# A change to a kernel

A Trainium2 kernel in raw Bass. Each change is traced through the code before it is run; then its result is given, and at the end why.

## The inputs

From the reference program:

~~~python
kernel_name = 'mk_cond_resid_d2_seqx_r2_08221c'
_drawn_inputs = setup_inputs
def setup_inputs(seed: int=0):
    np.random.seed(seed)
    _w = jnp.asarray
    def _rec_inputs():
        import jax
        import jax.numpy as jnp
        _rk = jax.random.key(seed)
        x = -0.0003929 + 0.9999 * jax.random.normal(jax.random.fold_in(_rk, 1), (4, 1024, 1024), jnp.float32)
        _lenS = 1024 - jax.random.randint(jax.random.fold_in(_rk, 7), (4,), 0, max(1, 1024 // 4) + 1, jnp.int32)
        _lenS2 = 1024 - jax.random.randint(jax.random.fold_in(_rk, 8), (4,), 0, max(1, 1024 // 4) + 1, jnp.int32)
        cond_2048 = 0.00782532 + 1.00527 * jax.random.normal(jax.random.fold_in(_rk, 11), (4, 1024), jnp.float32)
        return (x, cond_2048)
    x, cond_2048 = _rec_inputs()
    def _L0_cond_setup():
        import jax, jax.numpy as jnp
        import numpy as np
        HEADS = 16
        EPS = 1e-06
        def _rms_norm(x, g):
            xf = x.astype(jnp.float32)
            y = xf * jax.lax.rsqrt(jnp.mean(xf * xf, axis=-1, keepdims=True) + EPS)
            return y.astype(x.dtype) * g
        key = jax.random.key(seed)
        ks = jax.random.split(key, 6)
        b, n, dim, emb_dim = (4, 1024, 1024, 1024)
        d_head = dim // HEADS
        return {'x': jax.random.normal(ks[0], (b, n, dim), jnp.float32), 'emb': jax.random.normal(ks[1], (b, 1, emb_dim), jnp.float32), 'W_emb': jax.random.normal(ks[2], (emb_dim, 2 * dim), jnp.float32) * emb_dim ** (-0.5), 'b_emb': jnp.zeros((2 * dim,), jnp.float32), 'g_norm': jnp.ones((dim,), jnp.float32), 'W_qkv': jax.random.normal(ks[3], (dim, 3 * dim), jnp.float32) * dim ** (-0.5), 'g_q': jnp.ones((d_head,), jnp.float32), 'g_k': jnp.ones((d_head,), jnp.float32), 'W_out': jax.random.normal(ks[4], (dim, dim), jnp.float32) * dim ** (-0.5)}
    _L0_cond_all = _L0_cond_setup()
    _L0_cond_in = {k: v for k, v in _L0_cond_all.items() if k in ('W_emb', 'b_emb', 'g_norm', 'W_qkv', 'g_q', 'g_k', 'W_out')}
    del _L0_cond_all
    def _L1_cond_setup():
        import jax, jax.numpy as jnp
        import numpy as np
        key = jax.random.key(seed)
        k1, k2, k3 = jax.random.split(key, 3)
        B, L, D, K = (4, 2048, 1024, 4)
        x = jax.random.normal(k1, (B, L, D), dtype=jnp.float32)
        w = jax.random.normal(k2, (K, 1, D), dtype=jnp.float32) * 0.1
        b = jax.random.normal(k3, (D,), dtype=jnp.float32) * 0.1
        return {'x': x, 'w': w, 'b': b}
    _L1_cond_all = _L1_cond_setup()
    _L1_cond_in = {k: v for k, v in _L1_cond_all.items() if k in ('b',)}
    del _L1_cond_all
    return {'x': x, 'cond_2048': cond_2048, 'L0_cond_W_emb': _L0_cond_in['W_emb'], 'L0_cond_b_emb': _L0_cond_in['b_emb'], 'L0_cond_g_norm': _L0_cond_in['g_norm'], 'L0_cond_W_qkv': _L0_cond_in['W_qkv'], 'L0_cond_g_q': _L0_cond_in['g_q'], 'L0_cond_g_k': _L0_cond_in['g_k'], 'L0_cond_W_out': _L0_cond_in['W_out'], 'L1_cond_b': _L1_cond_in['b']}
def setup_inputs(seed=0):
    import zlib
    import numpy as np
    out = dict(_drawn_inputs(seed))
    spreads = {'L0_cond_b_emb': (0.0, 0.1),
     'L0_cond_g_norm': (1.0, 0.578),
     'L0_cond_g_q': (1.0, 0.6),
     'L0_cond_g_k': (1.0, 0.6)}
    factors = {}
    for name, (base, spread) in spreads.items():
        noise = np.random.default_rng([zlib.crc32(name.encode()), seed]).standard_normal(out[name].shape)
        drawn = base * np.exp(spread * noise) if base else spread * noise
        out[name] = jnp.asarray(drawn.astype(out[name].dtype))
    for name, factor in factors.items():
        out[name] = (out[name] * factor).astype(out[name].dtype)
    return out
~~~

## The kernel

This version passes the check below. Parts that the changes do not touch are left out, as marked.

~~~python
from contextlib import ExitStack
import numpy as np
import concourse.bass as bass
from concourse import mybir
P = 128
F32 = mybir.dt.float32
F16 = mybir.dt.float16
U32 = mybir.dt.uint32
I32 = mybir.dt.int32
ALU = mybir.AluOpType
ACT = mybir.ActivationFunctionType
AX = mybir.AxisListType
RMAX = bass.bass_isa.ReduceOp.max
EPS = 1e-6
DH = 64
# ... lines 16 to 18 left out
QKV_DOWN = 2.0 ** -16
QK_UP = 64.0
P_SHIFT = 12 * float(np.log(2.0))
EXPONENT = 0x7F800000
TINY = 1e-30
def need(eng, sem, count):
    if isinstance(count, int) and count <= 0:
        return
    eng.wait_ge(sem, count)
def dims(x, W_qkv):
    B, N, D = x.shape
# ... lines 30 to 32 left out
def bass_cond_attention_conv(nc, x, cond, W_emb, b_emb, g_norm, W_qkv, g_q, g_k, W_out, b_conv, out):
    B, N, D, K = dims(x, W_qkv)
    U = B * K
    with ExitStack() as ctx:
        def sb(name, shape, dt):
            return ctx.enter_context(nc.sbuf_tensor(name, shape, dt))
        const = dict(
            eye32=sb("eye32", [P, P], F32), eye16=sb("eye16", [P, P], F16),
# ... lines 41 to 47 stand in the diff
            l_scale=sb("l_scale", [P, 1], F32),
            taps=sb("taps", [P, B, K], F32), conv_b=sb("conv_b", [P, K], F32),
            power=sb("power", [P, 4 * K], F32),
        )
        w_dram = nc.dram_tensor("w_dram", [K, P, K, 2, 6 * DH], F16, kind="Internal").ap()
        xn_dram = nc.dram_tensor("xn_dram", [U - K, P, K * 2 * P], F16, kind="Internal").ap()
        o_dram = nc.dram_tensor("o_dram", [B * (K // 2) * K, P, 4 * P], F16, kind="Internal").ap()
# ... lines 55 to 57 left out
def prepare(nc, const, w_dram, mod_dram, x, cond, W_emb, b_emb, g_norm, W_qkv, g_q, g_k, W_out, b_conv):
    B, N, D, K = dims(x, W_qkv)
# ... lines 60 to 62 left out
    with ExitStack() as ctx:
        def sb(name, shape, dt):
            return ctx.enter_context(nc.sbuf_tensor(name, shape, dt))
        def psum(name, shape, dt):
            return ctx.enter_context(nc.psum_tensor(name, shape, dt))
        def sem(name):
            return ctx.enter_context(nc.semaphore(name))
# ... lines 70 to 136 left out
        def _(sp):
# ... lines 138 to 141 left out
            sp.dma_start(gq[:, 0, :], g_q.rearrange("(a d) -> a d", a=1).to_broadcast([P, DH])).then_inc(g_in, 16)
            sp.dma_start(gq[:, 1, :], g_k.rearrange("(a d) -> a d", a=1).to_broadcast([P, DH])).then_inc(g_in, 16)
# ... lines 144 to 160 left out
        def _(pool):
            nc.gpsimd.memset(const["eye32"][:], 0.0).then_inc(eye, 1)
# ... lines 163 to 169 left out
            nc.gpsimd.tensor_copy(const["eye16"][:], const["eye32"][:]).then_inc(eyed, 1)
# ... lines 171 to 175 left out
        def _(act):
            act.wait_ge(wo_scaled, 1)
            for c in range(K):
                nc.scalar.activation(const["wo"][:, c, 0, :], wo_raw[:, c, :], ACT.Copy,
                                     scale=wo_top[:, 3:4]).then_inc(wo_hi, 1)
            for c in range(K):
# ... lines 182 to 184 left out
                for j in range(3):
                    nc.scalar.activation(by_head(c, 0, j), raw_by_head(c, j), ACT.Copy,
                                         scale=wq_inv[:, c:c + 1]).then_inc(wq_hi, 1)
            act.wait_ge(emb_mm, K)
            nc.scalar.activation(ss_row[:], ps_row[:], ACT.Copy).then_inc(emb_row, 1)
        @block.tensor
        def _(pe):
            pe.wait_ge(small_in, 64)
            pe.wait_ge(eyed, 1)
            nc.tensor.transpose(ps_s[:, 0:rows], small[:], const["eye32"][0:rows, 0:rows]).then_inc(small_t, 1)
            pe.wait_ge(small_c, 1)
            cT = smallT[:, 0:B * K].rearrange("p (b c) -> p c b", c=K)
            for c in range(K):
                pe.wait_ge(emb_in[c % 2], 16 * (c // 2 + 1))
                for n in range(NE):
                    last = nc.tensor.matmul(ps_row[:, n * 512:(n + 1) * 512], cT[:, c, :],
                                            emb_w[:, c % 2, n * 512:(n + 1) * 512], start=(c == 0), stop=(c == K - 1))
                last.then_inc(emb_mm, 1)
            pe.wait_ge(emb_row, 1)
            for m in range(2 * K):
                last = nc.tensor.transpose(ps_t[:, m * B:(m + 1) * B], ss_row[:, m * P:(m + 1) * P],
                                           const["eye32"][0:B, 0:B])
            last.then_inc(emb_t, 1)
            pe.wait_ge(mod_done, 1)
            nc.tensor.transpose(ps_s[0:B * 2 * K, 0:P], wide[:].rearrange("p b i k -> p (b i k)"),
                                const["eye32"][:]).then_inc(mod_t, 1)
        @block.vector
        def _(v):
            steps = [0]
            def step(ins):
                steps[0] += 1
                ins.then_inc(dve, 1)
                v.wait_ge(dve, steps[0])
            def power_of_two(out, in_):
                step(nc.vector.tensor_scalar(in_, in_, TINY, None, ALU.max))
                step(nc.vector.tensor_scalar(out.bitcast(U32), in_.bitcast(U32), EXPONENT, None, ALU.bitwise_and))
# ... lines 221 to 223 left out
            step(nc.vector.tensor_tensor(const["g_qk"][:], gq[:, 0, :], gq[:, 1, :], ALU.mult))
            step(nc.vector.tensor_reduce(gmax[:, 0:1], const["g_qk"][:], axis=AX.X, op=ALU.max,
                                         apply_absolute_value=True))
            power_of_two(gmax[:, 1:2], gmax[:, 0:1])
            step(nc.vector.reciprocal(gmax[:, 2:3], gmax[:, 1:2]))
# ... lines 229 to 238 stand in the diff
                                             const["eye32"][:], ALU.add))
                step(nc.vector.tensor_reduce(wo_max[:, c:c + 1], wo_raw[:, c, :], axis=AX.X, op=ALU.max,
# ... lines 241 to 244 left out
            step(nc.vector.reciprocal(wo_top[:, 3:4], wo_top[:, 2:3]))
            nc.vector.tensor_scalar(wo_top[:, 3:4], wo_top[:, 3:4], W_UP, None, ALU.mult).then_inc(wo_scaled, 1)
# ... lines 247 to 251 left out
            for c in range(K):
# ... lines 253 to 257 left out
                nc.vector.tensor_scalar(wq_inv[:, c:c + 1], wq_inv[:, c:c + 1], W_UP, None,
                                        ALU.mult).then_inc(wq_scaled, 1)
                v.wait_ge(wq_scaled, c + 1)
                for j in range(3):
                    v.wait_ge(wq_hi, 3 * c + j + 1)
                    for h in range(2):
                        last = nc.vector.scalar_tensor_tensor(
# ... lines 265 to 267 left out
                last.then_inc(wq_lo, 1)
# ... lines 269 to 307 left out
            step(nc.vector.reciprocal(const["back"][:], const["y_scale"][:]))
            step(nc.vector.tensor_copy(const["taps"][:], smallT[:, 0:B * K].rearrange("p (b c) -> p b c", c=K)))
            step(nc.vector.tensor_scalar(const["taps"][:, B - 1, :], const["taps"][:, B - 1, :], 1.0, None, ALU.add))
            step(nc.vector.tensor_copy(const["conv_b"][:], smallT[:, row_cb:rows]))
def main(nc, const, w_dram, mod_dram, xn_dram, o_dram, x, W_qkv, out):
    B, N, D, K = dims(x, W_qkv)
    U = B * K
    NS = 2 * K
    HN = N // 2
    KH = K // 2
    NG = K // 2
# ... lines 319 to 325 stand in the diff
        def sb(name, shape, dt):
            return ctx.enter_context(nc.sbuf_tensor(name, shape, dt))
        def psum(name, shape, dt):
            return ctx.enter_context(nc.psum_tensor(name, shape, dt))
        def sem(name):
            return ctx.enter_context(nc.semaphore(name))
        w_sb = sb("w_sb", [P, K, 2, 6 * DH], F16)
        xn_sb = sb("xn_sb", [P, K, 2 * K, P], F16)
        stage = sb("stage", [P, 2, 2 * KH, 3 * DH], F32)
        x_in = sb("x_in", [P, D], F32)
        qk_pair = sb("qk_pair", [P, 2, 2, KH, 2 * DH], F16)
        stack = sb("stack", [P, 2, 4, N], F16)
        v_pair = sb("v_pair", [P, 2, 2 * K, 2 * DH], F16)
# ... lines 339 to 349 stand in the diff
        eye_x = sb("eye_x", [P, P], F32)
        one = sb("one", [P, 1], F32)
        y_now = sb("y_now", [P, 2], F32)
        yT = sb("yT", [P, 4, H + QG], F32)
        ends = sb("ends", [P, K, H], F32)
        acc = sb("acc", [P, 4, QG], F32)
        pair = sb("pair", [P, 2, D], F16)
        pairT = sb("pairT", [P, 2 * K, P], F16)
        rows = sb("rows", [P, 2, D], F32)
        neg = sb("neg", [P, NS], F32)
        bias = sb("bias", [P, NS], F32)
        total = sb("total", [P, 2 * NS], F32)
        ms = sb("ms", [P, 4 * KH], F32)
        rs = sb("rs", [P, 4 * KH], F32)
        msx = sb("msx", [P, 4, 3], F32)
        scores = psum("scores", [P, 2, N], F32)
        values = psum("values", [P, 512], F32)
        proj = psum("proj", [P, 2, 512], F32)
        misc = psum("misc", [P, 512], F32)
        gate = sem("gate")
        w_in = [sem(f"w_in{i}") for i in range(4)]
        xn_in = [sem(f"xn_in{i}") for i in range(K)]
# ... lines 372 to 398 left out
        max_done = sem("max_done")
        bias_done = sem("bias_done")
        exp_done = sem("exp_done")
        hi_done = sem("hi_done")
        lo_done = sem("lo_done")
# ... lines 404 to 416 stand in the diff
        oT_ld = sem("oT_ld")
        last_oT_ld = [sem(f"last_oT_ld{i}") for i in range(NG)]
# ... lines 419 to 439 left out
        def in_units(unit, eng, load_rows=None):
            for u in range(U):
                if load_rows and u % K == 0 and u // K + 1 < B:
                    load_rows(u // K + 1)
                unit(u, u % 2, qkv=u + 1 < U, xs=u + K < U, outs=u >= K, fins=u > K)
        last_oT = [xn_sb[:, 2 * i:2 * i + 2].rearrange("p a c n -> p (a c n)").rearrange(
            "p (c s n) -> p c s n", c=K, s=2) for i in range(NG)]
        last_xr = [w_sb[:].rearrange("p c s n -> p (c s n)").bitcast(F32)[:, i * D:(i + 1) * D].rearrange(
            "p (a n) -> p a n", a=2) for i in range(3)]
# ... lines 449 to 455 stand in the diff
            return NS * u + s
        def static(u):
            return isinstance(u, int)
        @block.sync
        def _(sp):
            def passed():
                sp.sem_inc(gate, 1)
            def load_rows(b):
                need(sp, x_mod, K * b)
                sp.dma_start(rows[:].rearrange("p i n -> p (i n)"),
                             mod_dram[b].rearrange("(a i) k p -> a (i k p)", a=1).to_broadcast([P, 2 * D])
# ... lines 467 to 502 left out
            def transpose_p(u, s):
                sp.wait_ge(lo_done, slot(u, s) + 1)
# ... lines 505 to 509 left out
            def store_o(u, g):
                sp.wait_ge(o_low, NG * u + g + 1)
                passed()
                sp.dma_start(o_dram[bass.ds((u // K) * (NG * K) + g * K + u % K, 1)].rearrange("a p n -> (a p) n"),
                             oT_pair[:].rearrange("p s n -> p (s n)")).then_inc(o_st, 16)
            def load_oT(T):
                need(sp, op_mm, 2 * T)
                passed()
                sp.wait_ge(o_st, 16 * (NG * (T + K - 1) + 2))
# ... lines 519 to 533 left out
            def unit(u, par, qkv, xs, outs, fins):
# ... lines 535 to 538 left out
                begun = not (static(u) and u == 0)
# ... lines 540 to 600 left out
            def load_last_oT(g):
                sp.wait_ge(o_st, 16 * (NG * (U - 1) + g + 1))
# ... lines 603 to 631 left out
        def _(pe):
            def score(u, p, par):
# ... lines 634 to 639 left out
                for i, j in ((0, 2), (0, 3), (1, 2)):
                    for n in range(2):
                        for h in range(2):
                            rows_ = slice(DH * h, DH * h + DH)
                            last = nc.tensor.matmul(scores[:, h, n * HN:(n + 1) * HN],
# ... lines 645 to 647 left out
                            if i == 1 and n == 1:
                                last.then_inc(qk_done, 1)
# ... lines 650 to 656 stand in the diff
                        pe.wait_ge(pT_in[4 * (g % 2) + i], 16 * (2 * u + g // 2 + 1))
                for c in range(part * KH, (part + 1) * KH):
                    for i, j in ((0, 0), (1, 0), (0, 1)):
                        for h in range(2):
                            first = 4 * (g % 2) + h
                            last = nc.tensor.matmul(
                                values[DH * h:DH * h + DH, 0:QG].rearrange("p (a n) -> p a n", a=2),
                                v_pair[:, par, 2 * c + h, DH * i:DH * i + DH],
                                pT[:, first:first + 3:2, j * K + c, :],
# ... lines 666 to 681 stand in the diff
                    if t == 0:
                        need(pe, h_ev, 3 * w)
# ... lines 684 to 687 left out
                for c in range(2 * q0, 2 * q1):
                    if t == 0 and c % 2 == 0:
                        pe.wait_ge(w_in[c // 2], 16 * (w + 1))
                    for i, j in ((0, 0), (0, 1), (1, 0)):
                        last = nc.tensor.matmul(proj[:, t % 2, 0:6 * DH], xn_sb[:, t, i * K + c, :], w_sb[:, c, j, :],
                                                start=(c == 0 and i == j == 0), stop=(c == K - 1 and i == 1))
                if q1 == 4:
                    last.then_inc(qkv_mm, 1)
            def stacks(w, hf, j, bank, free):
# ... lines 697 to 700 left out
                for a in range(2):
                    for t in range(KH):
                        last = nc.tensor.transpose(f16_bank[:, a, t * P:(t + 1) * P], qk_pair[:, j, a, t, :],
                                                   const["eye16"][:])
                last.then_inc(h_tr, 1)
            def out_product(T, par, hh, i, oT_, xr_, free):
# ... lines 707 to 715 left out
                for a in range(2):
                    last = nc.tensor.matmul(dst[:, a * P:(a + 1) * P], xr_[:, a, (2 * hh + i) * P:(2 * hh + i + 1) * P],
                                            eye_x[:], start=False, stop=(a == 1))
                if i == 1:
                    last.then_inc(op_mm, 1)
            def out_transposes(T, hh, free):
                pe.wait_ge(cv, 16 * T + 8 * (hh + 1))
                need(pe, *free)
                for a in range(2):
                    for i in range(2):
                        last = nc.tensor.transpose(misc[:, (2 * a + i) * P:(2 * a + i + 1) * P],
                                                   acc[:, 2 * hh + i, a * P:(a + 1) * P], const["eye32"][:])
                last.then_inc(f_tr, 1)
            def unit(u, par, qkv, xs, outs, fins):
                w, T = u + 1, u - K
                begun = not (static(u) and u == 0)
                for p in range(K):
                    score(u, p, par)
                    if p % 2 == 0 and p >= 4:
# ... lines 735 to 744 stand in the diff
                    if qkv:
                        for t, q0, q1 in quarters[p]:
                            project(w, t, q0, q1, T - 1 if fins else None)
                    if outs and p >= 5:
                        free0 = ((oT_ld, 8 * (T - par) + 16), (xr_ld, 16 * (T + 1)), (eye_done, T - par + 2),
                                 (qkv_ev, K * w + 7) if qkv else (y_ev, 2 * T - 1))
                        free1 = ((h_ev, 3 * w + 2) if qkv else (y_ev, 2 * T),)
# ... lines 752 to 765 left out
                    elif p == 1 and begun:
                        attend(u - 1, 3, 1 - par, 0)
                    if qkv and not outs and p == 5:
# ... lines 769 to 773 left out
            stacks(0, 0, 1, proj[:, 1, :], (qkv_ev, K))
            stacks(0, 1, 1, misc[:], (h_ev, 1))
# ... lines 776 to 782 stand in the diff
                T = U - K + i
# ... lines 784 to 791 left out
        @block.scalar
# ... lines 793 to 810 stand in the diff
                if t % KH == 0:
                    need(act, h_lo, 2 * (w - 1) + hf + 1)
                    need(act, v_lo, 2 * (w - 1) + hf + 1)
                nc.scalar.activation(stage[:, hf, 2 * (t % KH):2 * (t % KH) + 2, :],
                                     proj[:, t % 2, 0:6 * DH].rearrange("p (h n) -> p h n", h=2), ACT.Copy,
                                     scale=QKV_DOWN).then_inc(qkv_ev, 1)
            def squares(w, hf, free):
# ... lines 818 to 820 left out
                nc.scalar.activation(square[:].rearrange("p (t n) -> p t n", n=2 * DH),
                                     stage[:, hf, :, 0:2 * DH], ACT.Square).then_inc(h_sq, 1)
            def high_halves(w, hf):
                act.wait_ge(h_n, 2 * (2 * w + hf) + 2)
                need(act, h_tr, 4 * w + 2 * hf)
                for j in range(2):
                    last = nc.scalar.activation(
                        qk_pair[:, j, 0].rearrange("p t (h d) -> p (t h) d", d=DH),
                        stage[:, hf, :, j * DH:(j + 1) * DH], ACT.Copy)
                last.then_inc(h_hi, 1)
            def high_values(w, par, hf):
                act.wait_ge(qkv_ev, K * w + (hf + 1) * KH)
                need(act, pv_done, NG * (w - 1))
                nc.scalar.activation(v_pair[:, par, 2 * KH * hf:2 * KH * (hf + 1), 0:DH],
                                     stage[:, hf, :, 2 * DH:3 * DH], ACT.Copy).then_inc(v_hi, 1)
            def read_stacks(w, par, hf, j, count, bank, done=h_ev):
                act.wait_ge(h_tr, 4 * w + count + 1)
                nc.scalar.activation(stack[:, par, 2 * j:2 * j + 2, hf * HN:(hf + 1) * HN],
                                     bank.bitcast(F16).rearrange("p (a n) -> p a n", a=2),
                                     ACT.Copy).then_inc(done, 1)
# ... lines 841 to 846 left out
            def x_high(v, buffer, pair_, free):
# ... lines 848 to 869 stand in the diff
                nc.scalar.activation(eye_x[:], const["eye32"][:], ACT.Copy,
                                     scale=y_now[:, 1:2]).then_inc(eye_done, 2)
            def read_y(T, scales, hh):
# ... lines 873 to 875 left out
                nc.scalar.activation(yT[:, 2 * hh:2 * hh + 2, H:H + QG],
                                     proj[:, hh, :].rearrange("p (m n) -> p m n", m=2), ACT.Copy,
                                     scale=y_now[:, 0:1]).then_inc(y_ev, 1)
            def read_out(T, hh):
                act.wait_ge(f_tr, 2 * T + hh + 1)
                nc.scalar.activation(fin(hh), misc[:], ACT.Copy).then_inc(f_ev, 1)
            def unit(u, par, qkv, xs, outs, fins):
# ... lines 883 to 892 stand in the diff
                        if xs:
                            x_square(v, par, 2, x_in[:], (x_ld, 16 * (u + 1)), pair[:, 1], (xT_in, 16 * u))
                    if p == 1 and qkv:
                        read_projection(w, 1)
                    if p == 2 and qkv:
                        read_projection(w, 2)
                    if p == 3 and qkv:
                        read_projection(w, 4)
                    if p == 5:
                        if qkv:
# ... lines 903 to 906 left out
                    if p == 6:
                        if outs:
                            read_y(T, T - par + 2, 0)
                        if qkv:
                            read_stacks(w, 1 - par, 0, 0, 0, misc[:])
                            read_stacks(w, 1 - par, 0, 1, 1, proj[:, 1, :])
                        if qkv and outs:
                            high_halves(w, 1)
                    if qkv and outs and p == 7:
                        read_stacks(w, 1 - par, 1, 1, 2, misc[:], k_ev)
# ... lines 917 to 933 stand in the diff
                        read_projection(w, 0)
                    if p == 1 and xs:
                        x_high(v, x_in[:], pair, (xT_in, 16 * u))
                    if p == 2:
                        if fins:
                            read_out(T - 1, 0)
                        if qkv:
                            read_projection(w, 3)
                            squares(w, 0, (x_lo, v + 1) if xs else (h_ss, 2 * w))
                    if p == 3 and qkv:
# ... lines 944 to 974 left out
            read_stacks(0, 0, 1, 0, 3, proj[:, 0, :])
# ... lines 976 to 986 stand in the diff
                for hh in range(2):
# ... lines 988 to 992 left out
        def _(pool):
            def half_power(w, hf):
                pool.wait_ge(h_ms, 2 * w + hf + 1)
                need(pool, h_n, 2 * (2 * w + hf))
                nc.gpsimd.tensor_tensor(rs[:], ms[:], const["power"][:, 0:4 * KH], ALU.pow).then_inc(h_pw, 1)
            def half_low(w, hf):
                pool.wait_ge(h_hi, 2 * w + hf + 1)
                for j in range(2):
                    last = nc.gpsimd.tensor_tensor(
# ... lines 1002 to 1004 left out
                last.then_inc(h_lo, 1)
            def low_values(w, par, hf):
                pool.wait_ge(v_hi, 2 * w + hf + 1)
                vp = v_pair[:, par, 2 * KH * hf:2 * KH * (hf + 1), :]
                nc.gpsimd.tensor_tensor(vp[:, :, DH:2 * DH], stage[:, hf, :, 2 * DH:3 * DH], vp[:, :, 0:DH],
                                        ALU.subtract).then_inc(v_lo, 1)
# ... lines 1011 to 1014 left out
                                        ALU.pow).then_inc(x_pw, 1)
# ... lines 1016 to 1049 stand in the diff
                if v < K:
                    x_power(v, v % 4, 4)
            for hf in range(2):
                half_power(0, hf)
# ... lines 1054 to 1077 stand in the diff
                                      misc[:].bitcast(F16).rearrange("p (a n) -> p a n", a=2)).then_inc(k_ev, 1)
            def sums(w, hf):
                n = 2 * w + hf
                dve.wait_ge(h_sq, n + 1)
                nc.vector.tensor_reduce(ms[:], square[:].rearrange("p (t d) -> p t d", d=DH), axis=AX.X,
                                        op=ALU.add).then_inc(h_ss, 1)
                dve.wait_ge(h_ss, n + 1)
                nc.vector.tensor_scalar(ms[:], ms[:], 1.0 / (DH * QK_UP ** 2), const["eps_u"][:, bass.ds(w, 1)],
                                        ALU.mult, ALU.add).then_inc(h_ms, 1)
            def normalise(w, hf):
# ... lines 1088 to 1091 left out
                nc.vector.tensor_tensor(qk_, qk_, r_, ALU.mult).then_inc(h_n, 1)
# ... lines 1093 to 1095 left out
                nc.vector.tensor_tensor(q_, q_, g_, ALU.mult).then_inc(h_n, 1)
            def x_mean(v, i, ring):
                dve.wait_ge(x_sq, v + 1)
                need(dve, x_pw, v - ring + 1)
                nc.vector.tensor_scalar(msx[:, i, 1:2], msx[:, i, 0:1], 1.0 / D, EPS, ALU.mult,
                                        ALU.add).then_inc(x_ms, 1)
            def x_multiply(v, i, buffer):
                dve.wait_ge(x_pw, v + 1)
                dve.wait_ge(rows_in, 16 * (v // K) + 16)
                nc.vector.scalar_tensor_tensor(out=buffer, in0=buffer, scalar=msx[:, i, 2:3], in1=rows[:, 0],
                                               op0=ALU.mult, op1=ALU.mult).then_inc(x_mul, 1)
# ... lines 1107 to 1131 stand in the diff
                for i, name in enumerate(("y_scale", "back")):
                    nc.vector.tensor_scalar(y_now[:, i:i + 1], one[:], const[name][:, bass.ds(T, 1)], None,
                                            ALU.mult).then_inc(y_set, 1)
            def convolve(T, par, hh, i):
# ... lines 1136 to 1141 left out
                nc.vector.tensor_scalar(yT[:, m, 0:H], ends[:, c, :], const["carry"][:, bass.ds(T, 1)], None,
                                        ALU.mult).then_inc(halo, 1)
                for k in range(TAPS - 1, -1, -1):
                    if k == TAPS - 1:
                        nc.vector.tensor_scalar(acc[:, m, :], yT[:, m, k:k + QG], const["taps"][:, k, c:c + 1],
                                                const["conv_b"][:, c:c + 1], ALU.mult, ALU.add).then_inc(cv, 1)
                        dve.wait_ge(halo, 2 * n + 1)
                        nc.vector.tensor_copy(ends[:, c, :], yT[:, m, QG:QG + H]).then_inc(halo, 1)
                        dve.wait_ge(halo, 2 * n + 2)
                    else:
                        dve.wait_ge(cv, 4 * n + TAPS - 1 - k)
                        nc.vector.scalar_tensor_tensor(out=acc[:, m, :], in0=yT[:, m, k:k + QG],
                                                       scalar=const["taps"][:, k, c:c + 1], in1=acc[:, m, :],
                                                       op0=ALU.mult, op1=ALU.add).then_inc(cv, 1)
            def unit(u, par, qkv, xs, outs, fins):
                w, v, T = u + 1, u + K, u - K
                begun = not (static(u) and u == 0)
# ... lines 1159 to 1176 stand in the diff
                        if fins:
                            convolve(T - 1, 1 - par, 1, 0)
                    if p == 3 and fins:
                        convolve(T - 1, 1 - par, 1, 1)
                    if p == 4 and qkv:
                        normalise(w, 0)
                    if p == 5 and qkv:
                        sums(w, 1)
                    if p == 6 and qkv and not outs:
                        normalise(w, 1)
                    if p == 7 and outs:
# ... lines 1188 to 1197 stand in the diff
                        x_multiply(v, par, x_in[:])
                    if p == 3 and qkv:
                        sums(w, 0)
                    if p == 5 and qkv and outs:
# ... lines 1202 to 1206 left out
            for v in range(K):
                x_mean(v, v % 4, 4)
                x_multiply(v, v % 4, first_x[v])
                x_shift(v, first_x[v])
            for hf in range(2):
# ... lines 1212 to 1224 stand in the diff
                        convolve(T, T % 2, hh, i)
_INS = ["x", "cond_2048", "L0_cond_W_emb", "L0_cond_b_emb", "L0_cond_g_norm", "L0_cond_W_qkv",
# ... lines 1227 to 1242 left out
~~~

## The check

Each version is built for the chip and then run in the instruction-level simulator with its race detector on. The run must end, and the outputs must be finite and agree with the reference within bounds. A version can fail by a data race, a semaphore race, a deadlock, NaN or inf, wrong values, a read of memory that it has not written, or a refusal by the build. The simulator fills memory that was never written with NaN and refuses most reads of bytes that still belong to an earlier tile.

## Change 1, to the kernel above

~~~diff
--- before.py
+++ after.py
@@ -41,7 +41,6 @@
             wo=sb("wo", [P, K, 2, D], F16),
             eps_u=sb("eps_u", [P, U], F32),
             back=sb("back", [P, U], F32),
-            sel=sb("sel", [4, 2 * DH], F16),
             y_scale=sb("y_scale", [P, U], F32),
             carry=sb("carry", [P, U], F32),
             g_qk=sb("g_qk", [P, DH], F32),
@@ -229,10 +228,6 @@
             step(nc.vector.tensor_scalar(const["g_qk"][:], const["g_qk"][:], gmax[:, 2:3], None, ALU.mult))
             step(nc.vector.tensor_scalar(const["l_scale"][:], gmax[:, 1:2], DH ** -0.5 / QK_UP ** 2, None, ALU.mult))
             v.wait_ge(eyed, 1)
-            step(nc.vector.tensor_tensor(
-                const["sel"][:].rearrange("p (h d) -> p h d", d=DH),
-                const["eye32"][0:4, 0:2].rearrange("p (h a) -> p h a", a=1).to_broadcast([4, 2, DH]),
-                const["eye32"][0:4, 2:4].rearrange("p (h a) -> p h a", a=1).to_broadcast([4, 2, DH]), ALU.add))
             for c in range(K):
                 v.wait_ge(wo_in[c % 2], 16 * (c // 2 + 1))
                 step(nc.vector.tensor_tensor(wo_raw[:, c, c * P:(c + 1) * P], wo_raw[:, c, c * P:(c + 1) * P],
@@ -319,7 +314,7 @@
     QG = 2 * P
     TAPS = B
     H = TAPS - 1
-    INV_UP = 2.0 ** 22
+    PROB_UP = 2.0 ** 15
     x_t = x.rearrange("b n d -> (b n) d")
     out_t = out.rearrange("b n d -> (b n) d")
     with ExitStack() as ctx:
@@ -339,11 +334,7 @@
         prob = sb("prob", [P, 2, N], F32)
         p_pair = sb("p_pair", [P, 4, 2, N], F16)
         pT = sb("pT", [P, 8, 2 * K, P], F16)
-        inv = sb("inv", [P, 2, 4], F32)
-        inv_pair = sb("inv_pair", [P, 2, 2, 4], F16)
-        inv_row = sb("inv_row", [4, QG], F16)
-        inv_all = sb("inv_all", [P, QG], F32)
-        oT = sb("oT", [P, QG], F32)
+        inv = sb("inv", [P, 2, 2], F32)
         oT_pair = sb("oT_pair", [P, 2, QG], F16)
         oT_in = sb("oT_in", [P, K, 2, QG], F16)
         xr = sb("xr", [P, 2, HN], F32)
@@ -404,13 +395,7 @@
         pT_in = [sem(f"pT_in{i}") for i in range(8)]
         pv_done = sem("pv_done")
         inv_rc = sem("inv_rc")
-        inv_hi = sem("inv_hi")
         inv_done = sem("inv_done")
-        inv_tr = sem("inv_tr")
-        inv_ev = sem("inv_ev")
-        all_mm = sem("all_mm")
-        all_ev = sem("all_ev")
-        o_done = sem("o_done")
         o_hi = sem("o_hi")
         o_low = sem("o_low")
         o_st = sem("o_st")
@@ -449,7 +434,6 @@
         first_x = [pT[:, i].rearrange("p c n -> p (c n)").bitcast(F32) for i in range(K)]
         first_pair = [p_pair[:, i] for i in range(4)]
         square = x_in
-        inv_bank = values[0:4, QG:QG + P].bitcast(F16)
         def fin(hh):
             return acc[:, 2 * hh:2 * hh + 2, :].rearrange("p m n -> p (m n)")
         def slot(u, s):
@@ -650,7 +634,7 @@
             def attend(u, g, par, part):
                 n = NG * u + g
                 if part == 0:
-                    pe.wait_ge(inv_ev, n + 1)
+                    need(pe, o_low, n)
                     if g == 0:
                         pe.wait_ge(v_lo, 2 * u + 2)
                     for i in range(4):
@@ -666,16 +650,6 @@
                                 start=(c == 0 and i == j == 0), stop=(c == K - 1 and j == 1))
                 if part == 1:
                     last.then_inc(pv_done, 1)
-                    nc.tensor.matmul(values[:, QG:2 * QG], const["sel"][:], inv_row[:],
-                                     start=True, stop=True).then_inc(all_mm, 1)
-            def inverses(u, g):
-                n = NG * u + g
-                pe.wait_ge(inv_done, n + 1)
-                need(pe, o_done, n)
-                for a in range(2):
-                    last = nc.tensor.transpose(inv_bank[:, a * P:(a + 1) * P], inv_pair[:, g % 2, a, :],
-                                               const["eye16"][:])
-                last.then_inc(inv_tr, 1)
             def project(w, t, q0, q1, fins=None):
                 if q0 == 0:
                     need(pe, qkv_ev, K * w + t - 1)
@@ -735,10 +709,6 @@
                         attend(u, (p - 4) // 2, par, 1)
                     elif p % 2 == 0 and begun:
                         attend(u - 1, 2 + p // 2, 1 - par, 1)
-                    if p % 2 == 1 and p >= 3:
-                        inverses(u, (p - 3) // 2)
-                    elif p == 1 and begun:
-                        inverses(u - 1, 3)
                     if qkv and p == 7:
                         stacks(w, 1, 1, misc[:], (h_ev, 3 * w + 1))
                         stacks(w, 1, 0, proj[:, 0, :], (y_ev, 2 * T + 1) if outs else (qkv_ev, K * w + 7))
@@ -776,7 +746,6 @@
             stacks(0, 1, 0, proj[:, 0, :], (qkv_ev, K - 1))
             in_units(unit, pe)
             attend(U - 1, 2, 1, 1)
-            inverses(U - 1, 3)
             attend(U - 1, 3, 1, 0)
             attend(U - 1, 3, 1, 1)
             for i in range(K):
@@ -793,18 +762,22 @@
         def _(act):
             def exponent(u, p, h, par):
                 s = 2 * p + h
+                act.wait_ge(max_done, slot(u, s) + 1)
+                nc.scalar.activation(bias[:, s:s + 1], neg[:, s:s + 1], ACT.Copy,
+                                     scale=const["l_scale"][:, 0:1]).then_inc(bias_done, 1)
+                need(act, lo_done, slot(u, s) - 1)
                 act.wait_ge(bias_done, slot(u, s) + 1)
-                need(act, lo_done, slot(u, s) - 1)
-                if s % 4 == 0:
-                    need(act, inv_done, NG * u + s // 4 - 7)
+                if h == 0:
+                    need(act, inv_done, slot(u, s) - 2 * NS + 2)
                 nc.scalar.activation(prob[:, h, :], scores[:, h, :], ACT.Exp, bias=bias[:, s:s + 1],
                                      scale=const["l_scale"][:, 0:1],
                                      accum_out=total[:, par * NS + s:par * NS + s + 1]).then_inc(exp_done, 1)
             def high(u, p, h):
                 s = 2 * p + h
-                act.wait_ge(exp_done, slot(u, s) + 1)
+                act.wait_ge(inv_done, slot(u, s) + 1)
                 need(act, pT_in[(s + 4) % 8], 16 * (2 * u + (s + 4) // 8))
-                nc.scalar.activation(p_pair[:, s % 4, 0, :], prob[:, h, :], ACT.Copy).then_inc(hi_done, 1)
+                nc.scalar.activation(p_pair[:, s % 4, 0, :], prob[:, h, :], ACT.Copy,
+                                     scale=inv[:, p % 2, h:h + 1]).then_inc(hi_done, 1)
             def read_projection(w, t):
                 hf = t // KH
                 act.wait_ge(qkv_mm, K * w + t + 1)
@@ -848,22 +821,12 @@
                 act.wait_ge(x_mod, v + 1)
                 need(act, *free)
                 nc.scalar.activation(pair_[:, 0], buffer, ACT.Copy).then_inc(x_hi, 1)
-            def inverse_rows(u, g):
-                n = NG * u + g
-                act.wait_ge(inv_tr, n + 1)
-                need(act, all_mm, n)
-                nc.scalar.activation(inv_row[:], inv_bank, ACT.Copy).then_inc(inv_ev, 1)
-            def read_inverses(u, g):
-                n = NG * u + g
-                act.wait_ge(all_mm, n + 1)
-                need(act, o_done, n)
-                nc.scalar.activation(inv_all[:], values[:, QG:2 * QG], ACT.Copy,
-                                     scale=1.0 / INV_UP).then_inc(all_ev, 1)
             def o_high(u, g):
                 n = NG * u + g
-                act.wait_ge(o_done, n + 1)
+                act.wait_ge(pv_done, n + 1)
                 need(act, o_st, 16 * n)
-                nc.scalar.activation(oT_pair[:, 0], oT[:], ACT.Copy).then_inc(o_hi, 1)
+                nc.scalar.activation(oT_pair[:, 0], values[:, 0:QG], ACT.Copy,
+                                     scale=1.0 / PROB_UP).then_inc(o_hi, 1)
             def scaled_eye(T):
                 act.wait_ge(y_set, T + 2)
                 need(act, op_mm, 2 * T)
@@ -883,10 +846,6 @@
                 w, v, T = u + 1, u + K, u - K
                 begun = not (static(u) and u == 0)
                 for p in range(K):
-                    if p % 2 == 1 and p >= 3:
-                        inverse_rows(u, (p - 3) // 2)
-                    elif p == 1 and begun:
-                        inverse_rows(u - 1, 3)
                     if p == 0:
                         if fins:
                             read_y(T - 1, T + par, 1)
@@ -917,17 +876,13 @@
                     exponent(u, p, 0, par)
                     exponent(u, p, 1, par)
                     if p % 2 == 0 and p >= 4:
-                        read_inverses(u, (p - 4) // 2)
+                        o_high(u, (p - 4) // 2)
                     elif p % 2 == 0 and begun:
-                        read_inverses(u - 1, 2 + p // 2)
+                        o_high(u - 1, 2 + p // 2)
                     high(u, p, 0)
                     high(u, p, 1)
                     if qkv and not outs and p == 6:
                         high_halves(w, 1)
-                    if p % 2 == 0 and p >= 4:
-                        o_high(u, (p - 4) // 2)
-                    elif p % 2 == 0 and begun:
-                        o_high(u - 1, 2 + p // 2)
                     if qkv and p == 7:
                         read_stacks(w, 1 - par, 1, 0, 3, proj[:, 0, :])
                     if p == 0 and qkv:
@@ -976,11 +931,8 @@
             high_values(0, 0, 1)
             in_units(unit, act)
             read_y(U - K - 1, U - K, 1)
-            read_inverses(U - 1, 2)
             o_high(U - 1, 2)
-            inverse_rows(U - 1, 3)
             scaled_eye(U - K)
-            read_inverses(U - 1, 3)
             o_high(U - 1, 3)
             for i in range(K):
                 T = U - K + i
@@ -1016,34 +968,23 @@
             def x_low(v, buffer, pair_):
                 pool.wait_ge(x_hi, v + 1)
                 nc.gpsimd.tensor_tensor(pair_[:, 1], buffer, pair_[:, 0], ALU.subtract).then_inc(x_lo, 1)
-            def o_lower(u, g):
-                pool.wait_ge(o_hi, NG * u + g + 1)
-                nc.gpsimd.tensor_tensor(oT_pair[:, 1], oT[:], oT_pair[:, 0], ALU.subtract).then_inc(o_low, 1)
             def unit(u, par, qkv, xs, outs, fins):
                 w, v = u + 1, u + K
                 begun = not (static(u) and u == 0)
                 for p in range(K):
                     if p == 0 and xs:
                         x_power(v, par, 2)
-                    if p == 1 and begun:
-                        o_lower(u - 1, 2)
                     if p == 2 and xs:
                         x_low(v, x_in[:], pair)
-                    if p == 3 and begun:
-                        o_lower(u - 1, 3)
                     if p == 4 and qkv:
                         half_power(w, 0)
                         half_low(w, 0)
                         low_values(w, 1 - par, 0)
-                    if p == 5:
-                        o_lower(u, 0)
-                        if qkv:
-                            half_power(w, 1)
+                    if p == 5 and qkv:
+                        half_power(w, 1)
                     if p == 6 and qkv:
                         half_low(w, 1)
                         low_values(w, 1 - par, 1)
-                    if p == 7:
-                        o_lower(u, 1)
             for v in range(K + 2):
                 if v >= 2:
                     x_low(v - 2, first_x[v - 2], first_pair[(v - 2) % 4])
@@ -1054,24 +995,21 @@
                 half_low(0, hf)
                 low_values(0, 0, hf)
             in_units(unit, pool)
-            for g in range(2, 4):
-                o_lower(U - 1, g)
         @block.vector
         def _(dve):
             def maximum(u, p, h):
                 s = 2 * p + h
                 n = slot(u, s)
                 dve.wait_ge(qk_done, n + 1)
+                need(dve, bias_done, n - NS + 1)
                 nc.vector.tensor_reduce(neg[:, s:s + 1], scores[:, h, :], axis=AX.X, op=ALU.max,
                                         negate=True).then_inc(max_done, 1)
-                dve.wait_ge(max_done, n + 1)
-                nc.vector.tensor_scalar(bias[:, s:s + 1], neg[:, s:s + 1], const["l_scale"][:, 0:1], P_SHIFT,
-                                        ALU.mult, ALU.add).then_inc(bias_done, 1)
             def low(u, p, h):
                 s = 2 * p + h
                 dve.wait_ge(hi_done, slot(u, s) + 1)
-                nc.vector.tensor_tensor(p_pair[:, s % 4, 1, :], prob[:, h, :], p_pair[:, s % 4, 0, :],
-                                        ALU.subtract).then_inc(lo_done, 1)
+                nc.vector.scalar_tensor_tensor(out=p_pair[:, s % 4, 1, :], in0=prob[:, h, :],
+                                               scalar=inv[:, p % 2, h:h + 1], in1=p_pair[:, s % 4, 0, :],
+                                               op0=ALU.mult, op1=ALU.subtract).then_inc(lo_done, 1)
             def read_keys(w, par):
                 dve.wait_ge(h_tr, 4 * w + 3)
                 nc.vector.tensor_copy(stack[:, par, 2:4, HN:2 * HN],
@@ -1107,25 +1045,19 @@
             def x_shift(v, buffer):
                 dve.wait_ge(x_mul, v + 1)
                 nc.vector.tensor_tensor(buffer, buffer, rows[:, 1], ALU.add).then_inc(x_mod, 1)
-            def invert(u, g, par):
-                n = NG * u + g
-                dve.wait_ge(exp_done, slot(u, 4 * g) + 4)
-                need(dve, inv_tr, n - 1)
-                col = par * NS + 4 * g
-                nc.vector.reciprocal(inv[:, g % 2, :], total[:, col:col + 4]).then_inc(inv_rc, 1)
-                dve.wait_ge(inv_rc, n + 1)
-                one_ = inv[:, g % 2, :].rearrange("p (a h) -> p a h", a=2)
-                nc.vector.tensor_scalar(inv_pair[:, g % 2, :, 0:2], one_, INV_UP, None, ALU.mult).then_inc(inv_hi, 1)
-                dve.wait_ge(inv_hi, n + 1)
-                nc.vector.scalar_tensor_tensor(out=inv_pair[:, g % 2, :, 2:4], in0=one_, scalar=INV_UP,
-                                               in1=inv_pair[:, g % 2, :, 0:2], op0=ALU.mult,
-                                               op1=ALU.subtract).then_inc(inv_done, 1)
-            def scale_values(u, g):
-                n = NG * u + g
-                dve.wait_ge(all_ev, n + 1)
-                dve.wait_ge(pv_done, n + 1)
-                need(dve, o_low, n)
-                nc.vector.tensor_tensor(oT[:], values[:, 0:QG], inv_all[:], ALU.mult).then_inc(o_done, 1)
+            def invert(u, p, par, h0, h1):
+                s = 2 * p
+                dve.wait_ge(exp_done, slot(u, s) + h1)
+                nc.vector.reciprocal(inv[:, p % 2, h0:h1], total[:, par * NS + s + h0:par * NS + s + h1]
+                                     ).then_inc(inv_rc, h1 - h0)
+                dve.wait_ge(inv_rc, slot(u, s) + h1)
+                nc.vector.tensor_scalar(inv[:, p % 2, h0:h1], inv[:, p % 2, h0:h1], PROB_UP, None,
+                                        ALU.mult).then_inc(inv_done, h1 - h0)
+            def o_lower(u, g):
+                dve.wait_ge(o_hi, NG * u + g + 1)
+                nc.vector.scalar_tensor_tensor(out=oT_pair[:, 1], in0=values[:, 0:QG], scalar=1.0 / PROB_UP,
+                                               in1=oT_pair[:, 0], op0=ALU.mult,
+                                               op1=ALU.subtract).then_inc(o_low, 1)
             def set_scale(T):
                 need(dve, y_ev, 2 * T)
                 need(dve, eye_done, T)
@@ -1159,18 +1091,15 @@
                 for p in range(K):
                     maximum(u, p, 0)
                     maximum(u, p, 1)
-                    if p == 0:
-                        if xs:
-                            x_mean(v, par, 2)
-                        if begun:
-                            invert(u - 1, 3, 1 - par)
+                    if not outs:
+                        invert(u, p, par, 0, 1)
+                    if p == 0 and xs:
+                        x_mean(v, par, 2)
                     if p == 1:
                         if fins:
                             convolve(T - 1, 1 - par, 0, 1)
                         if xs:
                             x_shift(v, x_in[:])
-                    if p in (2, 4, 6):
-                        invert(u, p // 2 - 1, par)
                     if p == 2:
                         if outs and par == 0:
                             set_scale(T)
@@ -1188,10 +1117,11 @@
                         convolve(T, par, 0, 0)
                     elif p == 7 and qkv:
                         read_keys(w, 1 - par)
+                    invert(u, p, par, 0 if outs else 1, 2)
                     if p % 2 == 0 and p >= 4:
-                        scale_values(u, (p - 4) // 2)
+                        o_lower(u, (p - 4) // 2)
                     elif p % 2 == 0 and begun:
-                        scale_values(u - 1, 2 + p // 2)
+                        o_lower(u - 1, 2 + p // 2)
                     low(u, p, 0)
                     low(u, p, 1)
                     if p == 0 and xs:
@@ -1212,13 +1142,12 @@
                 sums(0, hf)
                 normalise(0, hf)
             in_units(unit, dve)
-            invert(U - 1, 3, 1)
-            scale_values(U - 1, 2)
+            o_lower(U - 1, 2)
             set_scale(U - K)
             convolve(U - K - 1, 1, 0, 1)
             for i in range(2):
                 convolve(U - K - 1, 1, 1, i)
-            scale_values(U - 1, 3)
+            o_lower(U - 1, 3)
             for T in range(U - K, U):
                 for hh in range(2):
                     for i in range(2):
~~~

### Trace

1. Hunks in order.
- `const["sel"]` and its build step go.
- `INV_UP` becomes `PROB_UP = 2.0 ** 15`.
- `inv` shrinks to [P,2,2]; `inv_pair`, `inv_row`, `inv_all`, `oT` go.
- Seven semaphores and `inv_bank` go.
- PE: `attend` part 0 waits on `o_low`; the sel matmul and `inverses` go.
- ACT: `exponent` makes `bias` itself; `high` scales by `inv`; `o_high` reads `values`; `inverse_rows` and `read_inverses` go.
- Pool: `o_lower` leaves.
- DVE: `maximum` loses the bias op; `low` multiplies by `inv`; `invert` runs per p; `o_lower` arrives; call sites and tail change.

2. Sizes: D=1024, so K=8, U=32, NS=16, NG=4. `slot(u,s)=16u+s`.

3. Arithmetic. Does dropping `P_SHIFT` or the new scale overflow fp16? The bias is `l_scale * (-max)`, so exp is at most 1 and `total` is about 1 or more. `inv` = 32768/total, at most about 32768, so `prob*inv` stays below 65504. The pair hi/lo then sums to 2^15·p/total; `values` carries 2^15, and both `o_high` and `o_lower` multiply by `1.0 / PROB_UP`. The old path gave values/total, where the shift cancelled. The result agrees. A typical entry near 32 leaves a residual well inside fp16.

4. `neg` and `bias`. DVE writes `neg[s]`, increments `max_done`; ACT waits `slot+1`, writes `bias[s]`, then waits `bias_done slot+1` before Exp, so the same-engine read is guarded. Overwrite of `neg[s]` one unit later: `need(dve, bias_done, n - NS + 1)`; for u=1, s=0, n=16, this waits for 1, exactly the earlier reader. Overwrite of `bias[s]`: the Exp that read it finished before DVE's `invert` and later ACT waits on `inv_done`. Closed. An ACT Copy with a [P,1] scale operand is also the form of `scale=wo_top[:, 3:4]`, and the Trainium skill's ScalarE page allows per-partition pointer scales.

5. `invert` counts. Without `outs`: the first call increments 1 and waits `slot+1`; the second increments 1 and waits `slot+2`. With `outs`: one call increments 2 and waits `slot+2`. At u=0, p=3: counts 7 then 8. At u=31, p=7: slot 510, ending at 512. The in-place multiply waits on `inv_rc`, so the read-after-write that the Trainium skill's VectorE page warns of is fenced. One engine increments each semaphore.

6. `inv` reuse at p+2. The reciprocal for p waits `exp_done` of p; that Exp waited `lo_done` at least `slot-1`, which means low of (p-1, 0) finished, hence both lows of p-2, each of which waited for its `high`. Both readers are ordered. `low` reads `inv` after `hi_done`, and `high` waited `inv_done slot+1`, so the DVE write is complete.

7. `total` reuse after two units: at h=0, `inv_done` must reach `slot-32+2`. For u=2, s=0 that is 2, both columns read. `prob[h]` is rewritten only after `lo_done slot-1`, the low of s-2. Closed.

8. `values` bank. PE part 1 increments `pv_done`; ACT `o_high` waits n+1; DVE `o_lower` waits `o_hi` n+1, so ACT and DVE never read the bank together. PE's next part 0 waits `o_low` n, which follows both reads. No other code shown in `main` uses the bank, since the sel matmul and `inv_bank` went. The DVE op has one PSUM input and one SBUF input, which the Trainium skill's PSUM page permits; ACT reading PSUM is legal.

9. `oT_pair`. ACT half: `need(act, o_st, 16 * n)`. DVE half: behind `o_hi`, so behind the same store. `store_o` waits `o_low`, which follows `o_hi`. Ordered.

10. Deadlock: `high(p)` now depends on DVE's `invert` at p. Does any DVE work ahead of that `invert` need ACT work behind `high(p)`?
- p=0: `x_mean` needs `x_square`, printed ahead of ACT's p==1 block and of the exponents.
- p=1: `x_shift` needs DVE's own multiply; `convolve` (0,1) needs the `read_y` at the earlier p=6.
- p=2: `set_scale` needs `y_ev` 2T, from `read_y(T-1,…,1)` at p=0.
- p=4: `normalise(w,0)` needs Pool's power after DVE's `sums(w,0)` at p=3, fed by `squares` behind `high(2)`.
- p=5: `sums(w,1)` needs `squares(w,1)`, whose call is in a left-out line; the p==5 `if qkv:` block ahead of the exponents fits it.
- p=6 without `outs`: `normalise(w,1)` needs Pool's p=5 power; `high_halves(w,1)` after `high(6)` only consumes it.
- p=7 without `outs`: `read_keys` needs PE stacks at p=7, fed by Pool's `half_low` after that `high_halves` of p=6.
- p=7 with `outs`: `convolve(T,…,0,0)` needs `read_y` at p=6, ahead of the exponents.
None points behind `high(p)`.

11. The attend chain. PE part 0 for g=0 runs at p=3 and needs `o_low` 4u, from `o_lower(u-1,3)` at DVE p=2. Part 0 for g=1 at p=5 needs `o_lower(u,0)` at p=4. That one needs `o_high` at ACT p=4, which needs part 1 at PE p=4, issued after `score(4)`, and does not need `high(4)`. A middle trip, p=0 of u=1: part 1 of (0,2), then `o_high(0,2)`, `o_lower(0,2)`, then lows. Acyclic.

12. New link: `o_high(n)` now precedes `high(p)`, so transposes of p wait for the store of n-1. `o_low` n-1 is raised at DVE p-2, before low(p-2). If SP queued that store after the transposes of p, a cycle would form. SP's unit lines are left out. The old Pool `o_lower` ran at odd p, before the next even p, so a store queued at odd p closes this; the printed lines show no cycle.

13. Tail. DVE: `o_lower(31,2)`, `set_scale`, three convolves, `o_lower(31,3)`. ACT: `read_y`, `o_high(31,2)`, `scaled_eye`, `o_high(31,3)`. PE: part 1 of g=2, then g=3 parts, part 0 waiting `o_low` 127, raised by `o_lower(31,2)`. `scaled_eye` needs `y_set`, raised before the DVE convolves. No cycle appears.

14. Operand legality: `low` mixes an fp32 tensor, fp32 [P,1] scalar and fp16 second input, all full-partition SBUF; increments of 2 already occur with `eye_done`. Memory shrinks. No printed line uses a removed name.

15. Weighing: no fault is found. The riskiest new access is DVE reading `values` beside ACT and PE; `dve.wait_ge(o_hi, NG * u + g + 1)` and `need(pe, o_low, n)` close it. The residual doubt is the unseen SP store position. The forecast is a pass.

Verdict before the run: it passes the check (chance of passing: 83 in 100).

### Result

The version passed the check. It also gave the right result on a Trainium2 chip.

## Why change 1 passed

A near version failed with a data race:

~~~text
PsumBankConflict: PSUM bank conflict (core 0): PE WRITE(values) and the earlier DVE READ(values) both use PSUM bank 4, partitions 0-31, and nothing orders them: the earlier instruction is DVE instruction #235 and engine PE is only synchronized with DVE instructions through #228.
[cut]
~~~

From that version to this one:

~~~diff
--- before.py
+++ after.py
@@ -355,5 +355,5 @@
         msx = sb("msx", [P, 4, 3], F32)
         scores = psum("scores", [P, 2, N], F32)
-        values = psum("values", [P, 2, QG], F32)
+        values = psum("values", [P, 512], F32)
         proj = psum("proj", [P, 2, 512], F32)
         misc = psum("misc", [P, 512], F32)
@@ -635,5 +635,5 @@
                 n = NG * u + g
                 if part == 0:
-                    need(pe, o_low, n - 1)
+                    need(pe, o_low, n)
                     if g == 0:
                         pe.wait_ge(v_lo, 2 * u + 2)
@@ -645,5 +645,5 @@
                             first = 4 * (g % 2) + h
                             last = nc.tensor.matmul(
-                                values[DH * h:DH * h + DH, g % 2, :].rearrange("p (a n) -> p a n", a=2),
+                                values[DH * h:DH * h + DH, 0:QG].rearrange("p (a n) -> p a n", a=2),
                                 v_pair[:, par, 2 * c + h, DH * i:DH * i + DH],
                                 pT[:, first:first + 3:2, j * K + c, :],
@@ -826,5 +826,5 @@
                 act.wait_ge(pv_done, n + 1)
                 need(act, o_st, 16 * n)
-                nc.scalar.activation(oT_pair[:, 0], values[:, g % 2, :], ACT.Copy,
+                nc.scalar.activation(oT_pair[:, 0], values[:, 0:QG], ACT.Copy,
                                      scale=1.0 / PROB_UP).then_inc(o_hi, 1)
             def scaled_eye(T):
@@ -1056,5 +1056,5 @@
             def o_lower(u, g):
                 dve.wait_ge(o_hi, NG * u + g + 1)
-                nc.vector.scalar_tensor_tensor(out=oT_pair[:, 1], in0=values[:, g % 2, :], scalar=1.0 / PROB_UP,
+                nc.vector.scalar_tensor_tensor(out=oT_pair[:, 1], in0=values[:, 0:QG], scalar=1.0 / PROB_UP,
                                                in1=oT_pair[:, 0], op0=ALU.mult,
                                                op1=ALU.subtract).then_inc(o_low, 1)
~~~

The easiest place to break is `values`: PE writes it, and after this change both ACT (`o_high`) and DVE (`o_lower`) read it directly. `need(pe, o_low, n)` in `attend` part 0 keeps it right. Count n is reached only when `o_lower` of group n-1 has finished, and that op waited on `o_hi`, so both readers are done before PE writes again. `pv_done` and `o_hi` order the write and the two reads within a group.

The near version split the tile as `values = psum("values", [P, 2, QG], F32)` and waited only for `need(pe, o_low, n - 1)`. One half is 256 × 4 = 1024 bytes, so both halves fill one 2048-byte bank. PE could write half `g % 2` while DVE still read the other half. The message says this: PE WRITE and DVE READ on bank 4, with DVE instruction #235 beyond the #228 that PE had waited for; that read is likely `o_lower` of the group before.

The deciding rule is a skill page's, and the message enforces it: two engines must be kept apart per PSUM bank and quadrant, disjoint columns included. By that page the near version can raise a collision on a chip when the write and the read overlap in time; that is not run.

The trace in hindsight. The forecast was right. Step 8 decided it, with `need(pe, o_low, n)` after both reads. One count is false: step 1 says that seven semaphores go, but the diff removes six (`inv_hi`, `inv_tr`, `inv_ev`, `all_mm`, `all_ev`, `o_done`) and keeps `inv_done`; nothing later in the trace rests on that count. The wait counts recompute: 16 − 16 + 1 = 1 for `bias_done`, 32 − 32 + 2 = 2 for `inv_done`, 510 + 2 = 512, and `o_low` 127 from group 126.

Step 12 rested on the left-out SP unit and guessed a store at odd p; step 10 guessed the `squares(w,1)` call, and step 11's part 0 at p=3 and p=5 is also in left-out lines. Step 10 passed over `eye_done` in `set_scale` and the convolves at p=2 and p=3. The pass settles that these form no deadlock in the run.

To carry over. When a change lets further engines read a matmul's PSUM tile directly, add up its bytes per bank and check that the next matmul waits for the last reader of that whole bank, even where it writes other columns.
